# Gated state-space scan times quantized-weight feed-forward, added to the input

A Trainium2 kernel in raw Bass, and a series of changes to it. Each change is traced through the code, then its result is given.

The kernel takes four batches of four 128-token tiles through a normalisation, a projection, a causal convolution and a chunked state-space scan. Each scan output tile is multiplied by a feed-forward output, whose weights are quantized on chip, and added to the input. PE, ACT, DVE, Pool and SP each run their own program, and running semaphore counts order them. The next batch's front work is spread over five shares per tile by `FRONT`, while `START` does the first batch's together with the weights. PSUM banks have fixed roles: 0 and 1 serve the gate, the convolution channels and the feed-forward's first layer, 2 and 3 the weight sums and the scan items, 4 and 5 the transposes and the decay exponents, 6 the step sizes and Mamba output, 7 the rest.

## The inputs

The reference program's inputs, by name, type and shape:

~~~text
L0_attn_hidden_states: float32 [4, 512, 256]
L0_attn_in_proj_w: float32 [1344, 256]
L0_attn_conv_w: float32 [768, 4]
L0_attn_conv_b: float32 [768]
L0_attn_dt_bias: float32 [64]
L0_attn_A_log: float32 [64]
L0_attn_D: float32 [64]
L0_attn_norm_w: float32 [512]
L0_attn_out_proj_w: float32 [256, 512]
L0_ffn_w_gate_up: float32 [2048, 256]
L0_ffn_w_proj: float32 [256, 1024]
~~~

## The kernel

This version passes the check below. Parts that the changes do not touch are left out, as marked.

~~~python
from contextlib import ExitStack
import numpy as np
import concourse.bass as bass
from concourse import mybir
F32 = mybir.dt.float32
F16 = mybir.dt.float16
BF16 = mybir.dt.bfloat16
ALU = mybir.AluOpType
ACT = mybir.ActivationFunctionType
P = 128
BATCH, SEQ, DM = 4, 512, 256
TPB = SEQ // P
TILES = BATCH * TPB
DIN, HEADS, STATE, TAPS = 512, 64, 128, 4
HD = DIN // HEADS
CONV = DIN + 2 * STATE
NCH = CONV // P
CB, CC = NCH - 2, NCH - 1
PROJ = DIN + CONV + HEADS
KT = DM // P
HID = 4 * DM
HALVES = HID // 512
HT = HID // P
GROUP = 64
EPS = 1e-5
EPS32 = float(np.finfo(np.float32).eps)
SIZES = [64, 32, 16, 8, 4, 2, 1]
LV = len(SIZES)
NSEG = LV + 1
SEG_END, SEG_START = LV - 1, LV
E_ALL, E_ONE = NSEG, NSEG + 1
ROUNDS = (NSEG + 2) // 2
DECAYS = range(2), range(2, ROUNDS)
# ... lines 34 to 38 left out
NQ = KT * 2 * HALVES + HT // 2
QR = 4
ITEMS = [[("level", l) for l in range(LV)] + [("off", 0)] * (i > 0) + [("state", 0)] * (i < TPB - 1)
         for i in range(TPB)]
FLAT = [(i, kind, l) for i in range(TPB) for kind, l in ITEMS[i]]
POOL_PRE = {1, 4}
N_ITEMS = len(FLAT)
def is_pre(kind, l):
    return kind == "state" or (kind == "level" and l < LV - 1)
def on_pool(kind, l):
    return kind == "level" and l in POOL_PRE
FIRST_OF = [sum(len(x) for x in ITEMS[:i]) for i in range(TPB + 1)]
PRE_AT = [sum(is_pre(k, l) for _, k, l in FLAT[:n]) for n in range(N_ITEMS + 1)]
PREP_AT = [sum(is_pre(k, l) and on_pool(k, l) for _, k, l in FLAT[:n]) for n in range(N_ITEMS + 1)]
PREV_AT = [PRE_AT[n] - PREP_AT[n] for n in range(N_ITEMS + 1)]
POST_AT = [sum(k != "state" for _, k, _ in FLAT[:n]) for n in range(N_ITEMS + 1)]
ST_AT = [sum(k == "state" for _, k, _ in FLAT[:n]) for n in range(N_ITEMS + 1)]
ITEM_OF_PRE = [n for n in range(N_ITEMS) if is_pre(FLAT[n][1], FLAT[n][2])]
N_PREP, N_PREV, N_POST, N_ST = PREP_AT[-1], PREV_AT[-1], POST_AT[-1], ST_AT[-1]
XR, TR = 4, 5
TURN_H, DOWN = 1, 3
GATE_UP = 2
TURN_Y, MAMBA = [5, 4, 4, 4], [6, 5, 5, 5]
CB_NEXT = 5
SIDE, SHARES = 4, 5
FRONT = {(0, 0): [("turn_x", 0)], (0, 1): [("dt", 0)], (0, 2): [("gate", 0)], (0, 3): [("gate", 1), ("gate", 2)],
         (0, 4): [("gate", 3)],
         (1, 0): [("conv", 0)], (1, 1): [("conv", 1)], (1, 2): [("decays", 0)], (1, 4): [("decays", 1)],
         (2, 0): [("conv", 2)], (2, 1): [("conv", 3)], (2, 2): [("conv", 4)],
         (3, 0): [("conv", 5)], (3, 1): [("back_x", 0), ("back_x", 1)], (3, 3): [("back_x", 2)],
         (3, 4): [("back_x", 3), ("back_b", 0)]}
START = [("turn_x", 0), ("dt", 0), ("gate", 0), ("gate", 1), ("weights", 0), ("gate", 2), ("gate", 3),
         ("weights", 1), ("conv", 0), ("weights", 2), ("conv", 1), ("weights", 3), ("conv", 2), ("weights", 4),
         ("conv", 3), ("weights", 5), ("conv", 4), ("weights", 6), ("conv", 5), ("weights", 7), ("back_x", 0),
         ("back_x", 1), ("weights", 8), ("back_x", 2), ("back_x", 3), ("weights", 9), ("back_b", 0), ("weights", 10),
         ("decays", 0), ("weights", 11), ("decays", 1)]
WF_IN = "wf_even_in", "wf_odd_in"
WEIGHTS_AHEAD = 2
assert [k for part, k in START if part == "weights"] == list(range(NQ))
DT_STEPS = 12
def user_before(n, ring, uses):
    if n >= ring:
        return 0, n - ring
    return 1, max(m for m in range(uses) if m % ring == n % ring)
def constants():
    k = np.arange(P)[:, None]
# ... lines 85 to 94 left out
N_CONST = P * (1 + NSEG + 1 + LV)
def build(nc, x_in, wi_in, wo_in, wf_in, cw_in, cb_in, dtb_in, alog_in, d_in, nw_in, const_in, out):
    with ExitStack() as ctx:
        def sb(name, shape, dt=F32):
            return ctx.enter_context(nc.sbuf_tensor(name, shape, dt))
        def sem(name):
            return ctx.enter_context(nc.semaphore(name))
        bank = [ctx.enter_context(nc.psum_tensor(f"bank{i}", [P, 512], F32)) for i in range(8)]
        GB, UB = bank[0], bank[1]
        SCAN = [bank[2], bank[3]]
        TB = [bank[4], bank[5]]
        MB, OB = bank[6], bank[7]
# ... lines 107 to 119 left out
        def segm(k):
            return cst[:, P * (1 + k):P * (2 + k)]
# ... lines 122 to 166 left out
        hr = sb("hr", [P, 1])
        hhiT = sb("hhiT", [P, HID], F16)
        hloT = sb("hloT", [P, HID], F16)
        wstage = hh[:].rearrange("p a (b c) -> p (a b) c", c=512)
        wabs, wscale, wpos, wneg = (
            buf[:].rearrange("p a c -> p (a c)")[:, 0:QR * 256].bitcast(BF16).rearrange("p (b c) -> p b c", c=512)
            for buf in (yacc, tf, src, res))
        dden = dneg
        fout = sb("fout", [P, 2, DM])
        names = """x0_in xr_in wi_in wo_in wf_even_in wf_odd_in small_in ident_in const_in
            groups_set mhalf_set aexp aneg_set wo_scaled
            q_cast q_abs q_sum q_scale q_pos q_neg q_dir q_hat q_diff q_done
            ln_stats ln_step ln_vareps ln_rstd ln_xn
            xnT_ps xnT_sb xhi_sb xlo_sb
            dt_ps dt_raw dt_neg dt_exp dt_step
            gate_ps gate_silu
            conv_ps conv_a conv_b conv_c conv_d conv_e conv_out
            xnat_ps xnat_sb
            seg_ps seg_exp one_exp g_ps bnat_ps bnat_sb g_diag g_masked xdt_sb coef_sb y_init
# ... lines 186 to 191 left out
        def heads(ap):
            return ap.rearrange("p (h q) -> p h q", q=HD)
        def decay(t4, k):
            e = expo[:, t4, k, :] if isinstance(t4, int) else \
                expo[:, bass.ds(t4, 1), k, :].rearrange("p o h -> p (o h)")
            return spread(e)
        def at_expo(bb, k, n):
            e = expo[:, 0:TPB] if isinstance(bb, int) and bb % 2 == 0 else \
                expo[:, TPB:2 * TPB] if isinstance(bb, int) else expo[:, bass.ds((bb % 2) * TPB, TPB)]
            return e[:, :, k:k + n, :].rearrange("p i k h -> p k i h")
        def spread(ap):
            return ap.unsqueeze(2).to_broadcast([P, HEADS, HD])
        def at_tile(buf, t):
            return buf[:, t, :] if isinstance(t, int) else buf[:, bass.ds(t, 1), :].rearrange("p o n -> p (o n)")
        def at_tiles(buf, t, n):
            return buf[:, t:t + n, :] if isinstance(t, int) else buf[:, bass.ds(t, n), :]
        def tokens(buf, k, t, n):
            return buf[:, k, t:t + n] if isinstance(t, int) else buf[:, k, bass.ds(t, n)]
        block = ctx.enter_context(nc.Block())
        @block.sync
        def _(sp):
            def bcast(v):
                return v.rearrange("(o n) -> o n", o=1).to_broadcast([P, HEADS])
            xr = x_in.rearrange("(t p) d -> p t d", p=P)
            sp.dma_start(xall[:, 0:TPB, :], xr[:, 0:TPB, :]).then_inc(s["x0_in"], 16)
            sp.dma_start(ident, const_in[:, 0:P]).then_inc(s["ident_in"], 16)
            sp.dma_start(wi[:], wi_in.rearrange("(k p) n -> p k n", p=P)).then_inc(s["wi_in"], 16)
            sp.dma_start(dtb[:], bcast(dtb_in)).then_inc(s["small_in"], 16)
            sp.dma_start(aneg[:], bcast(alog_in)).then_inc(s["small_in"], 16)
            sp.dma_start(convw[:], cw_in.rearrange("(c p) k -> p c k", p=P)).then_inc(s["small_in"], 16)
            sp.dma_start(convb[:], cb_in).then_inc(s["small_in"], 16)
            sp.dma_start(normw[:], nw_in).then_inc(s["small_in"], 16)
            sp.dma_start(dskip[:], bcast(d_in)).then_inc(s["small_in"], 16)
            for r in range(2):
                sp.dma_start(wstage[:, 2 * r:2 * r + 2, :], wf_in[:, 2 * r:2 * r + 2, :])\
                    .then_inc(s[WF_IN[r % 2]], 16)
            sp.dma_start(cst[:, P:N_CONST], const_in[:, P:N_CONST]).then_inc(s["const_in"], 16)
            for r in range(2, NQ // 2):
                j = 2 * r % QR
                sp.wait_ge(s["q_abs"], 2 * r + 2 - QR)
                sp.dma_start(wstage[:, j:j + 2, :], wf_in[:, 2 * r:2 * r + 2, :])\
                    .then_inc(s[WF_IN[r % 2]], 16)
            sp.dma_start(wo[:], wo_in.rearrange("(k p) n -> p k n", p=P)).then_inc(s["wo_in"], 16)
            sp.dma_start(xall[:, TPB:TILES, :], xr[:, TPB:TILES, :]).then_inc(s["xr_in"], 16)
            with sp.Fori(0, TILES) as t:
                sp.wait_ge(s["out_ready"], t + 1)
                sp.dma_start(out[bass.ds(t * P, P), :], at_tile(xall, t)).then_inc(s["out_stored"], 16)
            sp.wait_ge(s["out_stored"], 16 * TILES)
        @block.tensor
        def _(pe):
            mm = nc.tensor.matmul
            def front_a(bb):
                pe.wait_ge(s["ln_xn"], bb * TPB + TPB)
                for k in range(KT):
                    for i in range(TPB):
                        last = nc.tensor.transpose(TB[k][:, P * i:P * (i + 1)], xn[:, i, P * k:P * (k + 1)], ident)
                    last.then_inc(s["xnT_ps"], 1)
            def front_dt(bb):
                pe.wait_ge(s["xnT_sb"], bb * KT + KT)
                for i in range(TPB):
                    for k in range(KT):
                        last = mm(MB[:, HEADS * i:HEADS * (i + 1)], xnT[:, k, P * i:P * (i + 1)],
                                  wi[:, k, DIN + CONV:PROJ], start=k == 0, stop=k == KT - 1)
                last.then_inc(s["dt_ps"], 1)
            def front_gate(bb, i):
                if i >= 2:
                    pe.wait_ge(s["gate_silu"], bb * TPB + i - 1)
                for k in range(KT):
                    last = mm(bank[i % 2][:], xnT[:, k, P * i:P * (i + 1)], wi[:, k, 0:DIN],
                              start=k == 0, stop=k == KT - 1)
                last.then_inc(s["gate_ps"], 1)
            def channels(bb, c):
                if c >= 2:
                    pe.wait_ge(s["conv_d"], bb * NCH + c - 1)
                for k in range(KT):
                    last = mm(bank[c % 2][:], wi[:, k, DIN + P * c:DIN + P * (c + 1)], xnT[:, k, :],
                              start=k == 0, stop=k == KT - 1)
                last.then_inc(s["conv_ps"], 1)
            def back_x(bb, i):
                if i >= 2:
                    pe.wait_ge(s["xnat_sb"], bb * TPB + i - 1)
                for c in range(NCH - 2):
                    last = nc.tensor.transpose(TB[i % 2][:, P * c:P * (c + 1)], xcT[:, c, P * i:P * (i + 1)], ident)
                last.then_inc(s["xnat_ps"], 1)
            def back_b(bb):
                pe.wait_ge(s["xnat_sb"], bb * TPB + TPB - 1)
                for i in range(TPB):
                    last = nc.tensor.transpose(TB[0][:, P * i:P * (i + 1)], xcT[:, CB, P * i:P * (i + 1)], ident)
                last.then_inc(s["bnat_ps"], 1)
# ... lines 281 to 290 left out
            def prepare(b, i):
                mm(OB[:, 0:P], xcT[:, CB, P * i:P * (i + 1)], xcT[:, CC, P * i:P * (i + 1)], start=True, stop=True)\
                    .then_inc(s["g_ps"], 1)
            def gate_up(b, i, q):
                if q == 1:
                    pe.wait_ge(s["ffn_h"], b * 2 * TPB + 2 * i + 1)
                for part, (dst, c0) in enumerate(((GB, 0), (UB, HALVES))):
                    n = 0
                    for half in (xhi, xlo):
                        for k in range(KT):
                            last = mm(dst[:], tokens(half, k, (b % 2) * SEQ + P * i, P), wq[:, 2 * HALVES * k + c0 + q, :],
                                      start=n == 0, stop=n == 2 * KT - 1)
                            n += 1
                last.then_inc(s["gu_ps"], 1)
            def scan_item(b, n, first):
                i, kind, l = FLAT[n]
                back, m = user_before(n, 2, N_ITEMS)
                if back == 0 or not first:
                    if FLAT[m][1] == "state":
                        pe.wait_ge(s["state_new"], (b - back) * N_ST + ST_AT[m + 1])
                    else:
                        pe.wait_ge(s["post"], (b - back) * N_POST + POST_AT[m + 1])
                if is_pre(kind, l):
                    if on_pool(kind, l):
                        pe.wait_ge(s["pre_p"], b * N_PREP + PREP_AT[n + 1])
                    else:
                        pe.wait_ge(s["pre_v"], b * N_PREV + PREV_AT[n + 1])
                    rhs = src[:, PRE_AT[n] % XR, :]
                elif kind == "level":
                    rhs = xdt[:, i % 2, :]
                else:
                    pe.wait_ge(s["state_new"], b * N_ST + i)
                    rhs = state[:]
                if kind == "level":
                    if l == 0:
                        pe.wait_ge(s["g_masked"], b * TPB + i + 1)
                    lhs = gmask[:, i % 2, l, :]
                elif kind == "off":
                    lhs = xcT[:, CC, P * i:P * (i + 1)]
                else:
                    lhs = bnat[:, i, :]
                mm(SCAN[n % 2][:], lhs, rhs, start=True, stop=True).then_inc(s["item_ps"], 1)
            def turn_h(t):
                pe.wait_ge(s["h_norm"], t + 1)
                for g in range(2):
                    for j in range(4):
                        c = 4 * g + j
                        last = nc.tensor.transpose(TB[g][:, P * j:P * (j + 1)], hn[:, P * c:P * (c + 1)], ident)
                    last.then_inc(s["hT_ps"], 1)
            def ffn_down(t):
                n = 0
                for g in range(2):
                    pe.wait_ge(s["hlo_sb"], 2 * t + g + 1)
                    for c in range(4 * g, 4 * g + 4):
                        for half in (hhiT, hloT):
                            last = mm(OB[:, 0:DM], half[:, P * c:P * (c + 1)],
                                      wq[:, KT * 2 * HALVES + c // 2, DM * (c % 2):DM * (c % 2 + 1)],
                                      start=n == 0, stop=n == 2 * HT - 1)
                            n += 1
                last.then_inc(s["ffn_ps"], 1)
            def turn_y(t):
                pe.wait_ge(s["hg_sb"], t + 1)
                for c in range(DIN // P):
                    last = nc.tensor.transpose(TB[0][:, P * c:P * (c + 1)], hg[:, P * c:P * (c + 1)], ident)
                last.then_inc(s["hgT_ps"], 1)
            def mamba_down(t):
                pe.wait_ge(s["hgT_sb"], t + 1)
                for c in range(DIN // P):
                    last = mm(MB[:, 0:DM], hgT[:, P * c:P * (c + 1)], wo[:, c, :], start=c == 0, stop=c == DIN // P - 1)
                last.then_inc(s["mamba_ps"], 1)
            def side(bb, i, j, first):
                if i > 0 and j == 0:
                    pe.wait_ge(s["ffn_h"], ((bb - 1) * TPB + i) * 2 + 2)
                for part, k in FRONT.get((i, j), []):
                    if part == "turn_x":
                        front_a(bb)
                    elif part == "dt":
                        if not first:
                            pe.wait_ge(s["mamba_out"], (bb - 1) * TPB - 1)
                        front_dt(bb)
                    elif part == "gate":
                        if k == 0:
                            pe.wait_ge(s["ffn_h"], (bb - 1) * TPB * 2 + 2)
                        front_gate(bb, k)
                    elif part == "conv":
                        channels(bb, k)
                    elif part == "decays":
                        if k == 0:
                            pe.wait_ge(s["dt_step"], (bb + 1) * DT_STEPS)
                        exponents(bb, DECAYS[k])
                    elif part == "back_x":
                        back_x(bb, k)
                    elif part == "back_b":
                        back_b(bb)
            def sequence(b, first, more):
                for i in range(TPB):
                    t = b * TPB + i
                    lo, hi = FIRST_OF[i], FIRST_OF[i + 1]
                    tail = i > 0 or not first
                    if i == 0:
                        pe.wait_ge(s["conv_d"], b * NCH + NCH)
                    elif i == 1 and more:
                        pe.wait_ge(s["gate_silu"], (b + 1) * TPB + TPB)
                    elif more:
                        pe.wait_ge(s["conv_d"], (b + 1) * NCH + (2 if i == 2 else CC))
                    else:
                        pe.wait_ge(s["ffn_h"], t * 2)
                    gate_up(b, i, 0)
                    for n in range(lo, hi):
                        scan_item(b, n, first)
                        if n == lo + TURN_H and tail:
                            if i == 0:
                                pe.wait_ge(s["bnat_sb"], b + 1)
                            elif i == 1 and more:
                                pe.wait_ge(s["xlo_sb"], (b + 2) * KT)
                            elif i == 2 and more:
                                pe.wait_ge(s["seg_exp"], (b + 2) * ROUNDS)
                            turn_h(t - 1)
                        if n == lo + DOWN and tail:
                            pe.wait_ge(s["g_masked"], t + 1)
                            ffn_down(t - 1)
                        if n == lo + GATE_UP:
                            gate_up(b, i, 1)
                        if n == lo + TURN_Y[i] and tail:
                            if i == 0 and more:
                                pe.wait_ge(s["xlo_sb"], (b + 2) * KT)
                            turn_y(t - 1)
                        if n == lo + MAMBA[i] and tail:
                            if i == 0 and more:
                                pe.wait_ge(s["dt_raw"], b + 2)
                            elif i > 1 or not first:
                                pe.wait_ge(s["mamba_out"], t - 1)
                            elif more:
                                pe.wait_ge(s["dt_raw"], 2)
                            mamba_down(t - 1)
                        if more and 0 <= n - lo - SIDE < SHARES - 1:
                            side(b + 1, i, n - lo - SIDE, first)
                        if n == lo + CB_NEXT and i < TPB - 1:
                            if tail:
                                pe.wait_ge(s["ffn_out"], t)
                            else:
                                pe.wait_ge(s["g_masked"], 1)
                            prepare(b, i + 1)
                    if more:
                        side(b + 1, i, SHARES - 1, first)
                if more:
                    pe.wait_ge(s["ffn_out"], (b + 1) * TPB - 1)
                    pe.wait_ge(s["conv_out"], (b + 2) * NCH)
                    prepare(b + 1, 0)
            def weights(c):
                pe.wait_ge(s["q_abs"], c + 1)
                if c >= 2:
                    pe.wait_ge(s["q_scale"], c - 1)
                mm(SCAN[c % 2][:], groups[:], wabs[:, c % QR, :], start=True, stop=True).then_inc(s["q_sum"], 1)
            pe.wait_ge(s["ident_in"], 16)
            for part, k in START:
                if part == "turn_x":
                    front_a(0)
                elif part == "dt":
                    pe.wait_ge(s["wi_in"], 16)
                    front_dt(0)
                elif part == "gate":
                    front_gate(0, k)
                elif part == "weights":
                    if k == 0:
                        pe.wait_ge(s["groups_set"], 3)
                    weights(k)
                elif part == "conv":
                    if k == 0:
                        pe.wait_ge(s["gate_silu"], TPB)
                    channels(0, k)
                elif part == "back_x":
                    if k == 0:
                        pe.wait_ge(s["xlo_sb"], KT)
                        pe.wait_ge(s["conv_out"], CB)
                    back_x(0, k)
                elif part == "back_b":
                    pe.wait_ge(s["conv_out"], CB + 1)
                    back_b(0)
                elif part == "decays":
                    if k == 0:
                        pe.wait_ge(s["bnat_sb"], 1)
                        pe.wait_ge(s["dt_step"], DT_STEPS)
                        pe.wait_ge(s["const_in"], 16)
                    exponents(0, DECAYS[k])
            pe.wait_ge(s["conv_out"], NCH)
            prepare(0, 0)
            pe.wait_ge(s["q_done"], NQ)
            pe.wait_ge(s["wo_scaled"], DIN // P)
            sequence(0, True, True)
# ... lines 481 to 486 left out
            turn_y(TILES - 1)
            pe.wait_ge(s["mamba_out"], TILES - 1)
            mamba_down(TILES - 1)
        @block.scalar
        def _(act):
            def run(out_ap, in_ap, func, name, **kw):
                nc.scalar.activation(out_ap, in_ap, func, **kw).then_inc(s[name], 1)
            def front_a(bb):
                for k in range(KT):
                    act.wait_ge(s["xnT_ps"], bb * KT + k + 1)
                    run(xnT[:, k, :], TB[k][:], ACT.Copy, "xnT_sb")
                    run(tokens(xhi, k, (bb % 2) * SEQ, SEQ), TB[k][:], ACT.Copy, "xhi_sb", scale=XS2)
            def front_dt(bb):
                act.wait_ge(s["dt_neg"], bb + 1)
                run(dexp[:], dneg[:], ACT.Exp, "dt_exp")
            def front_gate(bb, i):
                act.wait_ge(s["gate_ps"], bb * TPB + i + 1)
                run(at_tile(sgate, (bb % 2) * TPB + i), bank[i % 2][:], ACT.Silu, "gate_silu")
            def taps(bb, c):
                act.wait_ge(s["conv_ps"], bb * NCH + c + 1)
                if c >= 2:
                    act.wait_ge(s["conv_out"], bb * NCH + c - 1)
                run(ca[:, c % 2, :], bank[c % 2][:], ACT.Identity, "conv_a",
                    scale=convw[:, c, 3:4], bias=convb[:, c:c + 1])
                run(cb[:, c % 2, 1:SEQ], bank[c % 2][:, 0:SEQ - 1], ACT.Copy, "conv_b", scale=convw[:, c, 2:3])
            def conv_silu(bb, c):
                act.wait_ge(s["conv_e"], bb * NCH + c + 1)
                run(xcT[:, c, :], ca[:, c % 2, :], ACT.Silu, "conv_out")
            def back_x(bb, i):
                act.wait_ge(s["xnat_ps"], bb * TPB + i + 1)
                run(xnat[:, i, :], TB[i % 2][:], ACT.Copy, "xnat_sb")
            def back_b(bb):
                act.wait_ge(s["bnat_ps"], bb + 1)
                run(bnat[:].rearrange("p i n -> p (i n)"), TB[0][:], ACT.Copy, "bnat_sb")
            def exponents(bb, rounds):
                for r in rounds:
                    n = min(2, NSEG + 1 - 2 * r)
                    act.wait_ge(s["seg_ps"], bb * ROUNDS + r + 1)
                    run(at_expo(bb, 2 * r, n), TB[r % 2][:, 0:n * TPB * HEADS].rearrange(
                        "p (k i h) -> p k i h", i=TPB, h=HEADS), ACT.Exp, "seg_exp")
                if r == 1:
                    run(at_expo(bb, E_ONE, 1), da_all[:].unsqueeze(1), ACT.Exp, "one_exp")
            def half(b, i, q):
                t = b * TPB + i
                act.wait_ge(s["gu_ps"], t * 2 + q + 1)
                run(tf[:, q, :], GB[:], ACT.Silu, "ffn_silu", scale=1.0 / XS2)
            def norm_h(b, i):
                t = b * TPB + i
                act.wait_ge(s["ffn_h"], t * 2 + 2)
                run(hn, h, ACT.Square, "h_sumsq", accum_out=hss[:])
                act.wait_ge(s["h_sumsq"], t + 1)
                k = XS2 / HS2
                run(hv[:], hss[:], ACT.Copy, "h_var", scale=k * k / HID / XS2 ** 2, bias=EPS32 * k * k)
            def scale_h(b, i):
                t = b * TPB + i
                act.wait_ge(s["h_rstd"], t + 1)
                run(hn, h, ACT.Copy, "h_norm", scale=hr[:])
            def split_h(t):
                for g in range(2):
                    act.wait_ge(s["hT_ps"], t * 2 + g + 1)
                    run(hhiT[:, 512 * g:512 * (g + 1)], TB[g][:], ACT.Copy, "hhi_sb")
            def norm_y(t):
                act.wait_ge(s["hg_sb"], t + 1)
                run(hgT[:], hg[:], ACT.Square, "hg_sumsq", accum_out=hgss[:])
                act.wait_ge(s["hg_sumsq"], t + 1)
                run(hgv[:], hgss[:], ACT.Copy, "hg_var", scale=1.0 / DIN, bias=EPS)
            def ffn_out(t, i, behind):
                act.wait_ge(s["ffn_ps"], t + 1)
                if behind:
                    act.wait_ge(s["out_ready"], t - 1)
                run(fout[:, i % 2, :], OB[:, 0:DM], ACT.Silu, "ffn_out", scale=1.0 / HS2)
            def turn_y(t):
                act.wait_ge(s["hgT_ps"], t + 1)
                run(hgT[:], TB[0][:], ACT.Copy, "hgT_sb")
            def side(bb, i, j):
                for part, k in FRONT.get((i, j), []):
                    if part == "turn_x":
                        front_a(bb)
                    elif part == "gate":
                        front_gate(bb, k)
                    elif part == "conv":
                        taps(bb, k)
                    elif part == "decays":
                        exponents(bb, DECAYS[k])
                    elif part == "back_x":
                        if k == 0:
                            act.wait_ge(s["y_init"], bb * TPB)
                        back_x(bb, k)
                    elif part == "back_b":
                        back_b(bb)
                    if part == "gate" and k == 1:
                        front_dt(bb)
                for part, k in FRONT.get((i, j - 1), []):
                    if part == "conv":
                        if k == CC:
                            act.wait_ge(s["item_ps"], bb * N_ITEMS)
                        conv_silu(bb, k)
            def sequence(b, first, more):
                for i in range(TPB):
                    t = b * TPB + i
                    tail = i > 0 or not first
                    half(b, i, 0)
                    if tail:
                        split_h(t - 1)
                    half(b, i, 1)
                    if tail:
                        ffn_out(t - 1, i - 1, i > 2 or not first)
                        norm_y(t - 1)
                    if i > 0:
                        turn_y(t - 1)
                    for j in range(SHARES):
                        if more:
                            side(b + 1, i, j)
                        if i == 0 and j == 0 and tail:
                            turn_y(t - 1)
                        if j == 1:
                            norm_h(b, i)
                        if j == 2:
                            scale_h(b, i)
            def weights(c):
                if c % 2 == 0:
                    act.wait_ge(s[WF_IN[c // 2 % 2]], c // 4 * 16 + 16)
                if c >= QR:
                    act.wait_ge(s["q_sum"], c - QR + 1)
                run(wq[:, c, :], wstage[:, c % QR, :], ACT.Copy, "q_cast")
                run(wabs[:, c % QR, :], wstage[:, c % QR, :], ACT.Abs, "q_abs")
            for part, k in START:
                if part == "turn_x":
                    front_a(0)
                elif part == "dt":
                    act.wait_ge(s["small_in"], 16 * 6)
                    run(aneg[:], aneg[:], ACT.Exp, "aexp")
                    front_dt(0)
# ... lines 620 to 646 left out
        def _(pool):
            tt = nc.gpsimd.tensor_tensor
            def rsqrt(v, r, n_var, n_rstd, count):
                pool.wait_ge(s[n_var], count)
                tt(r, v, mhalf[:, 0:v.shape[1]], ALU.pow).then_inc(s[n_rstd], 1)
            def front_a(bb):
                rsqrt(vareps[:], rstd[:], "ln_vareps", "ln_rstd", bb + 1)
            def conv_add(bb, c):
                pool.wait_ge(s["conv_d"], bb * NCH + c + 1)
                tt(ca[:, c % 2, 1:SEQ], ca[:, c % 2, 1:SEQ], cb[:, c % 2, 1:SEQ], ALU.add).then_inc(s["conv_e"], 1)
            def pre(b, n, first):
# ... lines 658 to 667 left out
            def start_y(b, i):
                t = b * TPB + i
                pool.wait_ge(s["coef_sb"], t + 1)
                pool.wait_ge(s["xnat_sb"], t + 1)
                tt(heads(yacc[:, i % 2, :]), heads(xnat[:, i, :]), spread(coef[:, i % 2, :]),
                   ALU.mult).then_inc(s["y_init"], 1)
            def gate_y(t, i, gates):
                tt(hg[:], yacc[:, i % 2, :], at_tile(sgate, gates), ALU.mult).then_inc(s["hg_sb"], 1)
            def norm_y(t, i):
                rsqrt(hgv[:], hgr[:, i % 2:i % 2 + 1], "hg_var", "hg_rstd", t + 1)
            def join(t, i):
                pool.wait_ge(s["mamba_out"], t + 1)
                tt(at_tile(xall, t), at_tile(xall, t), fout[:, i % 2, :], ALU.add).then_inc(s["out_ready"], 1)
            def side(bb, i, j):
                for part, k in FRONT.get((i, j), []):
                    if part == "conv":
                        conv_add(bb, k)
            def sequence(b, first, more):
                for i in range(TPB):
# ... lines 687 to 692 left out
                    for n in range(lo, hi):
# ... lines 694 to 703 left out
                            pool.wait_ge(s["post"], b * N_POST + r + 1)
                            if n == lo:
                                pool.wait_ge(s["y_init"], t + 1)
                            else:
                                pool.wait_ge(s["y_add"], b * N_POST + r)
                            tt(yacc[:, i % 2, :], yacc[:, i % 2, :], res[:, r % TR, :], ALU.add)\
                                .then_inc(s["y_add"], 1)
                        if n == lo and tail:
                            gate_y(t - 1, i - 1, (b % 2) * TPB + i - 1 if i > 0 else ((b + 1) % 2) * TPB + TPB - 1)
                        if n == lo + TURN_Y[i] and tail:
                            norm_y(t - 1, i - 1)
                        if n == lo + 7 and tail:
                            join(t - 1, i - 1)
                        if n == lo + 1 and i == 0 and more:
                            front_a(b + 1)
                        if more and 0 <= n - lo - SIDE < SHARES - 1:
                            side(b + 1, i, n - lo - SIDE)
                        if n == lo + SIDE + 1:
                            rsqrt(hv[:], hr[:], "h_var", "h_rstd", t + 1)
                    if more:
                        side(b + 1, i, SHARES - 1)
# ... lines 725 to 728 left out
            for part, k in START:
                if part == "conv":
                    conv_add(0, k)
                elif part == "weights":
# ... lines 733 to 736 left out
                    tt(wpos[:, j, :], wpos[:, j, :], wscale[:, j, :], ALU.mult).then_inc(s["q_hat"], 1)
            pool.wait_ge(s["xr_in"], 16)
            sequence(0, True, True)
            with pool.Fori(1, BATCH - 1) as b:
# ... lines 741 to 746 left out
        def _(dve):
            v = nc.vector
            stt = v.scalar_tensor_tensor
            def front_stats(bb):
                for i in range(TPB):
                    v.bn_stats(stats[:, i, :], at_tile(xall, bb * TPB + i)).then_inc(s["ln_stats"], 1)
            def front_var(bb):
                dve.wait_ge(s["ln_stats"], bb * TPB + TPB)
                step = [0]
                def chain(ins):
                    step[0] += 1
                    ins.then_inc(s["ln_step"], 1)
                    dve.wait_ge(s["ln_step"], bb * 6 + step[0])
                mean, gap, spread_ = meanvar[:, :, 0], meanvar[:, :, 1], meanvar[:, :, 2]
                chain(v.tensor_tensor(mean, stats[:, :, 1], stats[:, :, 4], ALU.add))
                chain(v.tensor_scalar(mean, mean, 0.5, None, ALU.mult))
                chain(v.tensor_tensor(gap, stats[:, :, 1], stats[:, :, 4], ALU.subtract))
                chain(v.tensor_tensor(gap, gap, gap, ALU.mult))
                chain(v.tensor_tensor(spread_, stats[:, :, 2], stats[:, :, 5], ALU.add))
                chain(stt(spread_, gap, DM / 4.0, spread_, ALU.mult, ALU.add))
                v.tensor_scalar(vareps[:], spread_, 1.0 / DM, EPS, ALU.mult, ALU.add).then_inc(s["ln_vareps"], 1)
            def front_xn(bb):
                dve.wait_ge(s["ln_rstd"], bb + 1)
                for i in range(TPB):
                    v.tensor_scalar(xn[:, i, :], at_tile(xall, bb * TPB + i), meanvar[:, i, 0:1], rstd[:, i:i + 1],
                                    ALU.subtract, ALU.mult).then_inc(s["ln_xn"], 1)
            def front_xlo(bb):
                for k in range(KT):
                    dve.wait_ge(s["xhi_sb"], bb * KT + k + 1)
                    stt(tokens(xlo, k, (bb % 2) * SEQ, SEQ), TB[k][:], XS2, tokens(xhi, k, (bb % 2) * SEQ, SEQ),
                        ALU.mult, ALU.subtract).then_inc(s["xlo_sb"], 1)
            def front_dt(bb):
                dve.wait_ge(s["dt_ps"], bb + 1)
                v.tensor_tensor(dtraw[:], MB[:, 0:TPB * HEADS].rearrange("p (i h) -> p i h", h=HEADS),
                                dtb[:].unsqueeze(1).to_broadcast([P, TPB, HEADS]), ALU.add).then_inc(s["dt_raw"], 1)
                dve.wait_ge(s["dt_raw"], bb + 1)
                stt(dneg[:], dtraw[:], -1.0, dtraw[:], ALU.mult, ALU.min).then_inc(s["dt_neg"], 1)
# ... lines 784 to 836 left out
            def half(b, i, q):
                t = b * TPB + i
                dve.wait_ge(s["ffn_silu"], t * 2 + q + 1)
                v.tensor_tensor(h[:, 512 * q:512 * (q + 1)], tf[:, q, :], UB[:], ALU.mult).then_inc(s["ffn_h"], 1)
            def split_h(t):
                for g in range(2):
                    dve.wait_ge(s["hhi_sb"], t * 2 + g + 1)
                    v.tensor_tensor(hloT[:, 512 * g:512 * (g + 1)], TB[g][:], hhiT[:, 512 * g:512 * (g + 1)],
                                    ALU.subtract).then_inc(s["hlo_sb"], 1)
            def mamba_out(t, i):
                dve.wait_ge(s["hg_rstd"], t + 1)
                dve.wait_ge(s["ffn_out"], t + 1)
                dve.wait_ge(s["mamba_ps"], t + 1)
                stt(fout[:, i % 2, :], MB[:, 0:DM], hgr[:, i % 2:i % 2 + 1], fout[:, i % 2, :],
                    ALU.mult, ALU.mult).then_inc(s["mamba_out"], 1)
            def side(bb, i, j):
                for part, k in FRONT.get((i, j), []):
                    if part == "turn_x":
                        front_xlo(bb)
                    elif part == "dt":
                        front_dt(bb)
                    elif part == "conv":
                        conv_taps(bb, k)
            def sequence(b, first, more):
                for i in range(TPB):
# ... lines 862 to 873 left out
                    for n in range(lo, hi):
# ... lines 875 to 882 left out
                            v.tensor_tensor(state[:], SCAN[n % 2][:], state[:], ALU.add).then_inc(s["state_new"], 1)
                        else:
                            e = SEG_START if kind == "off" else (E_ONE if l == LV - 1 else l)
                            r = POST_AT[n]
                            back, before = user_before(r, TR, N_POST)
                            if back == 0 or not first:
                                dve.wait_ge(s["y_add"], (b - back) * N_POST + before + 1)
                            v.tensor_tensor(heads(res[:, r % TR, :]), heads(SCAN[n % 2][:]),
                                            decay((b % 2) * TPB + i, e), ALU.mult).then_inc(s["post"], 1)
                        if n == lo:
                            if tail:
                                dve.wait_ge(s["h_norm"], t)
                            half(b, i, 0)
                        if n == lo + TURN_H + 1 and tail:
                            split_h(t - 1)
                        if n == lo and i == 0 and more:
                            front_var(b + 1)
                        if n == lo + GATE_UP + 1:
                            half(b, i, 1)
                        if n == lo + GATE_UP and i == 0 and more:
                            front_xn(b + 1)
                        if n == lo + MAMBA[i] + 1 and tail:
                            mamba_out(t - 1, i - 1)
                        if more and 0 <= n - lo - SIDE < SHARES - 1:
                            side(b + 1, i, n - lo - SIDE)
                        if more and i == 1 and n < lo + 5:
                            dt_steps(b + 1, 2 + 2 * (n - lo), 4 + 2 * (n - lo))
                        if n == lo + CB_NEXT + 1 and i < TPB - 1:
                            prepare(b, i + 1)
                    if more:
                        side(b + 1, i, SHARES - 1)
# ... lines 914 to 918 left out
            def weight_signs(c):
                j = c % QR
                dve.wait_ge(s["q_sum"], c + 1)
                if c >= QR:
                    dve.wait_ge(s["q_done"], c - QR + 1)
                v.tensor_scalar(wscale[:, j, :], SCAN[c % 2][:], 1.0 / GROUP, 1e-8, ALU.mult, ALU.max)\
                    .then_inc(s["q_scale"], 1)
# ... lines 926 to 928 left out
            def weight_values(c):
                j = c % QR
                dve.wait_ge(s["q_hat"], c + 1)
                v.tensor_tensor(wpos[:, j, :], wpos[:, j, :], wq[:, c, :], ALU.subtract).then_inc(s["q_diff"], 1)
                dve.wait_ge(s["q_diff"], c + 1)
                v.tensor_tensor(wq[:, c, :], wq[:, c, :], wpos[:, j, :], ALU.add).then_inc(s["q_done"], 1)
            v.memset(groups[:], 0.0).then_inc(s["groups_set"], 1)
            dve.wait_ge(s["groups_set"], 1)
            for g in range(P // GROUP):
                at = slice(GROUP * g, GROUP * (g + 1))
                v.memset(groups[at, at], 1.0).then_inc(s["groups_set"], 1)
            dve.wait_ge(s["x0_in"], 16)
            for part, k in START:
                if part == "turn_x":
# ... lines 943 to 946 left out
                elif part == "dt":
                    dve.wait_ge(s["small_in"], 16 * 6)
                    front_dt(0)
                    dve.wait_ge(s["aexp"], 1)
# ... lines 951 to 961 left out
            weight_values(NQ - 1)
            dve.wait_ge(s["const_in"], 16)
            dve.wait_ge(s["wo_in"], 16)
            for c in range(DIN // P):
                v.tensor_scalar(wo[:, c, :], wo[:, c, :], normw[:, c:c + 1], None, ALU.mult).then_inc(s["wo_scaled"], 1)
            dve.wait_ge(s["xr_in"], 16)
            prepare(0, 0)
            sequence(0, True, True)
# ... lines 970 to 974 left out
def kernel(**inputs):
# ... lines 976 to 996 left out
    for name, v in arrays.items():
        v = np.ascontiguousarray(v)
        maps[f"in_{name}"] = v
        aps.append(nc.dram_tensor(f"in_{name}", v.shape, mybir.dt.from_np(v.dtype), kind="ExternalInput").ap())
    o = nc.dram_tensor("out_0", (BATCH * SEQ, DM), F32, kind="ExternalOutput").ap()
# ... lines 1002 to 1005 left out
~~~

## The check

Each version is built for the chip and then run in the instruction-level simulator with its race detector on. The run must end, and the outputs must be finite and agree with the reference within bounds. A version can fail by a data race (a PSUM bank conflict among them), a semaphore race, a deadlock, NaN or inf, wrong values, a read of memory that it has not written, or a refusal by the build. The simulator fills memory that was never written with NaN and refuses most reads of bytes that still belong to an earlier tile.

## Change 1, to the kernel above

~~~diff
--- before.py
+++ after.py
@@ -63,9 +63,9 @@
 SIDE, SHARES = 4, 5
 FRONT = {(0, 0): [("turn_x", 0)], (0, 1): [("dt", 0)], (0, 2): [("gate", 0)], (0, 3): [("gate", 1), ("gate", 2)],
          (0, 4): [("gate", 3)],
-         (1, 0): [("conv", 0)], (1, 1): [("conv", 1)], (1, 2): [("decays", 0)], (1, 4): [("decays", 1)],
-         (2, 0): [("conv", 2)], (2, 1): [("conv", 3)], (2, 2): [("conv", 4)],
-         (3, 0): [("conv", 5)], (3, 1): [("back_x", 0), ("back_x", 1)], (3, 3): [("back_x", 2)],
+         (1, 1): [("conv", 0)], (1, 2): [("conv", 1), ("decays", 0)], (1, 4): [("decays", 1)],
+         (2, 1): [("conv", 2)], (2, 2): [("conv", 3)], (2, 3): [("conv", 4)],
+         (3, 1): [("conv", 5)], (3, 2): [("back_x", 0), ("back_x", 1)], (3, 3): [("back_x", 2)],
          (3, 4): [("back_x", 3), ("back_b", 0)]}
 START = [("turn_x", 0), ("dt", 0), ("gate", 0), ("gate", 1), ("weights", 0), ("gate", 2), ("gate", 3),
          ("weights", 1), ("conv", 0), ("weights", 2), ("conv", 1), ("weights", 3), ("conv", 2), ("weights", 4),
~~~

The change edits `FRONT` so that the next batch's `conv` parts and `back_x` 0 and 1 run one share later in tiles 1 to 3. Two things are to be checked: whether `back_x` reads channels 0 to 3 of `xcT` only after their `conv_silu`, and whether the scalar engine's `item_ps` wait before `conv_silu` of `CC` can always be met.

PE calls `side` after items `lo + 4` to `lo + 7` and once after the loop. `back_x` 0 and 1, now in share (3, 2), wait for nothing themselves. In share (3, 0), however, `side` waits for `ffn_h` of tile 3's second half, which DVE raises after ACT's `half(b, 3, 1)`. ACT runs each `conv_silu` one share after its `conv`, so channels 0 to 4 finish at (1, 2), (1, 3), (2, 2), (2, 3) and (2, 4). All stand ahead of that `half` in ACT's queue, a strict FIFO by the Trainium skill's PSUM page. Channels 0 to 3 are written before `back_x` reads them.

`CC` is at (3, 1), so ACT meets its `item_ps` wait at (3, 2), asking for all of batch `b`'s items. The last is `lo + 7` of tile 3; it needs `post` of `lo + 5` and `state_new` from tile 2. Pool's `rsqrt` at `lo + 5` needs `norm_h`, which ACT ran in share 1. PE's next side wait after `CC`'s own, in `back_x` 2, follows the last item, and `h_norm` is awaited only in the next tile. No circle closes.

Verdict: it passes the check.

Result: the version passed the check.

## Change 2, to the kernel above

~~~diff
--- before.py
+++ after.py
@@ -58,14 +58,14 @@
 XR, TR = 4, 5
 TURN_H, DOWN = 1, 3
 GATE_UP = 2
-TURN_Y, MAMBA = [5, 4, 4, 4], [6, 5, 5, 5]
+TURN_Y, MAMBA = 4, 5
 CB_NEXT = 5
 SIDE, SHARES = 4, 5
-FRONT = {(0, 0): [("turn_x", 0)], (0, 1): [("dt", 0)], (0, 2): [("gate", 0)], (0, 3): [("gate", 1), ("gate", 2)],
-         (0, 4): [("gate", 3)],
-         (1, 0): [("conv", 0)], (1, 1): [("conv", 1)], (1, 2): [("decays", 0)], (1, 4): [("decays", 1)],
-         (2, 0): [("conv", 2)], (2, 1): [("conv", 3)], (2, 2): [("conv", 4)],
-         (3, 0): [("conv", 5)], (3, 1): [("back_x", 0), ("back_x", 1)], (3, 3): [("back_x", 2)],
+FRONT = {(0, 1): [("turn_x", 0)], (0, 2): [("dt", 0), ("gate", 0)], (0, 3): [("gate", 1)],
+         (0, 4): [("gate", 2), ("gate", 3)],
+         (1, 0): [("conv", 0)], (1, 1): [("conv", 1)], (1, 3): [("decays", 0)], (1, 4): [("decays", 1)],
+         (2, 0): [("conv", 2)], (2, 1): [("conv", 3)], (2, 3): [("conv", 4)],
+         (3, 0): [("conv", 5)], (3, 1): [("back_x", 0)], (3, 2): [("back_x", 1)], (3, 3): [("back_x", 2)],
          (3, 4): [("back_x", 3), ("back_b", 0)]}
 START = [("turn_x", 0), ("dt", 0), ("gate", 0), ("gate", 1), ("weights", 0), ("gate", 2), ("gate", 3),
          ("weights", 1), ("conv", 0), ("weights", 2), ("conv", 1), ("weights", 3), ("conv", 2), ("weights", 4),
@@ -261,7 +261,7 @@
                               start=k == 0, stop=k == KT - 1)
                 last.then_inc(s["gate_ps"], 1)
             def channels(bb, c):
-                if c >= 2:
+                if 2 <= c < CB:
                     pe.wait_ge(s["conv_d"], bb * NCH + c - 1)
                 for k in range(KT):
                     last = mm(bank[c % 2][:], wi[:, k, DIN + P * c:DIN + P * (c + 1)], xnT[:, k, :],
@@ -366,7 +366,7 @@
                         front_a(bb)
                     elif part == "dt":
                         if not first:
-                            pe.wait_ge(s["mamba_out"], (bb - 1) * TPB - 1)
+                            pe.wait_ge(s["mamba_out"], (bb - 1) * TPB)
                         front_dt(bb)
                     elif part == "gate":
                         if k == 0:
@@ -411,17 +411,13 @@
                             ffn_down(t - 1)
                         if n == lo + GATE_UP:
                             gate_up(b, i, 1)
-                        if n == lo + TURN_Y[i] and tail:
-                            if i == 0 and more:
-                                pe.wait_ge(s["xlo_sb"], (b + 2) * KT)
+                        if n == lo + TURN_Y and tail:
                             turn_y(t - 1)
-                        if n == lo + MAMBA[i] and tail:
-                            if i == 0 and more:
+                        if n == lo + MAMBA and tail:
+                            if i == 1 and more:
                                 pe.wait_ge(s["dt_raw"], b + 2)
                             elif i > 1 or not first:
                                 pe.wait_ge(s["mamba_out"], t - 1)
-                            elif more:
-                                pe.wait_ge(s["dt_raw"], 2)
                             mamba_down(t - 1)
                         if more and 0 <= n - lo - SIDE < SHARES - 1:
                             side(b + 1, i, n - lo - SIDE, first)
@@ -458,6 +454,8 @@
                 elif part == "conv":
                     if k == 0:
                         pe.wait_ge(s["gate_silu"], TPB)
+                    if k == CB:
+                        pe.wait_ge(s["conv_d"], CB)
                     channels(0, k)
                 elif part == "back_x":
                     if k == 0:
@@ -592,13 +590,10 @@
                     if tail:
                         ffn_out(t - 1, i - 1, i > 2 or not first)
                         norm_y(t - 1)
-                    if i > 0:
                         turn_y(t - 1)
                     for j in range(SHARES):
                         if more:
                             side(b + 1, i, j)
-                        if i == 0 and j == 0 and tail:
-                            turn_y(t - 1)
                         if j == 1:
                             norm_h(b, i)
                         if j == 2:
@@ -710,9 +705,9 @@
                                 .then_inc(s["y_add"], 1)
                         if n == lo and tail:
                             gate_y(t - 1, i - 1, (b % 2) * TPB + i - 1 if i > 0 else ((b + 1) % 2) * TPB + TPB - 1)
-                        if n == lo + TURN_Y[i] and tail:
+                        if n == lo + TURN_Y and tail:
                             norm_y(t - 1, i - 1)
-                        if n == lo + 7 and tail:
+                        if n == lo + MAMBA + 2 and tail:
                             join(t - 1, i - 1)
                         if n == lo + 1 and i == 0 and more:
                             front_a(b + 1)
@@ -901,7 +896,7 @@
                             half(b, i, 1)
                         if n == lo + GATE_UP and i == 0 and more:
                             front_xn(b + 1)
-                        if n == lo + MAMBA[i] + 1 and tail:
+                        if n == lo + MAMBA + 1 and tail:
                             mamba_out(t - 1, i - 1)
                         if more and 0 <= n - lo - SIDE < SHARES - 1:
                             side(b + 1, i, n - lo - SIDE)
~~~

The change makes `TURN_Y` and `MAMBA` single numbers, moves several `FRONT` parts, and drops or alters waits in `channels`, `side` and `sequence`. Two things are to be checked: whether every reader of `bank[c % 2]` is done before `channels` rewrites it for `CB` and `CC`, and whether `mamba_down` and `front_dt` write `MB` only after its previous contents are read.

`CB` is 4 and `CC` is 5, so `channels` waits for neither. `conv_d` is the count by which the starting kernel frees a bank. In `START` the new wait for `CB` covers channels 0 to 3, the last users of banks 0 and 1. In `side`, `CB` follows `scan_item` `lo + 7` of tile 2, which waits for `post` of `lo + 5`; DVE's queue has `conv_taps` of channel 2, with its `conv_d`, at `lo + 4`, ahead of that post. `CC`, at (3, 0), follows the `ffn_h` wait for both halves of tile 3, whose own `gate_up` waited for `conv_d` of channels 0 to 4. Both banks are free.

`MB` is written by `mamba_down` at `lo + 5` and by `front_dt` after `lo + 6` of tile 0. `front_dt` waits for `mamba_out` `4b`, which counts tile `4b - 1`, written one item earlier. In the first batch its `xnT_sb` count lies behind `front_xn(1)`, queued after DVE's `front_dt(0)`. While a batch follows, tile 1's `mamba_down` waits for `dt_raw` `b + 2`, that `front_dt`'s read; the others wait for `mamba_out` `t - 1`. Each write finds `MB` read. The `xlo_sb` wait dropped before tile 0's `turn_y` is not missed, since `turn_x` now follows `mamba_down`, which waited for `hgT_sb`.

Verdict: it passes the check.

Result: the version passed the check.

## Change 3, on top of change 2

~~~diff
--- before.py
+++ after.py
@@ -72,7 +72,6 @@
          ("conv", 3), ("weights", 5), ("conv", 4), ("weights", 6), ("conv", 5), ("weights", 7), ("back_x", 0),
          ("back_x", 1), ("weights", 8), ("back_x", 2), ("back_x", 3), ("weights", 9), ("back_b", 0), ("weights", 10),
          ("decays", 0), ("weights", 11), ("decays", 1)]
-WF_IN = "wf_even_in", "wf_odd_in"
 WEIGHTS_AHEAD = 2
 assert [k for part, k in START if part == "weights"] == list(range(NQ))
 DT_STEPS = 12
@@ -173,7 +172,7 @@
             for buf in (yacc, tf, src, res))
         dden = dneg
         fout = sb("fout", [P, 2, DM])
-        names = """x0_in xr_in wi_in wo_in wf_even_in wf_odd_in small_in ident_in const_in
+        names = """x0_in xr_in wi_in wo_in wf_in small_in ident_in const_in
             groups_set mhalf_set aexp aneg_set wo_scaled
             q_cast q_abs q_sum q_scale q_pos q_neg q_dir q_hat q_diff q_done
             ln_stats ln_step ln_vareps ln_rstd ln_xn
@@ -222,15 +221,11 @@
             sp.dma_start(convb[:], cb_in).then_inc(s["small_in"], 16)
             sp.dma_start(normw[:], nw_in).then_inc(s["small_in"], 16)
             sp.dma_start(dskip[:], bcast(d_in)).then_inc(s["small_in"], 16)
-            for r in range(2):
-                sp.dma_start(wstage[:, 2 * r:2 * r + 2, :], wf_in[:, 2 * r:2 * r + 2, :])\
-                    .then_inc(s[WF_IN[r % 2]], 16)
+            sp.dma_start(wstage, wf_in[:, 0:QR, :]).then_inc(s["wf_in"], 16)
             sp.dma_start(cst[:, P:N_CONST], const_in[:, P:N_CONST]).then_inc(s["const_in"], 16)
-            for r in range(2, NQ // 2):
-                j = 2 * r % QR
-                sp.wait_ge(s["q_abs"], 2 * r + 2 - QR)
-                sp.dma_start(wstage[:, j:j + 2, :], wf_in[:, 2 * r:2 * r + 2, :])\
-                    .then_inc(s[WF_IN[r % 2]], 16)
+            for r in range(1, NQ // QR):
+                sp.wait_ge(s["q_abs"], QR * r)
+                sp.dma_start(wstage, wf_in[:, QR * r:QR * (r + 1), :]).then_inc(s["wf_in"], 16)
             sp.dma_start(wo[:], wo_in.rearrange("(k p) n -> p k n", p=P)).then_inc(s["wo_in"], 16)
             sp.dma_start(xall[:, TPB:TILES, :], xr[:, TPB:TILES, :]).then_inc(s["xr_in"], 16)
             with sp.Fori(0, TILES) as t:
@@ -599,8 +594,8 @@
                         if j == 2:
                             scale_h(b, i)
             def weights(c):
-                if c % 2 == 0:
-                    act.wait_ge(s[WF_IN[c // 2 % 2]], c // 4 * 16 + 16)
+                if c % QR == 0:
+                    act.wait_ge(s["wf_in"], c // QR * 16 + 16)
                 if c >= QR:
                     act.wait_ge(s["q_sum"], c - QR + 1)
                 run(wq[:, c, :], wstage[:, c % QR, :], ACT.Copy, "q_cast")
~~~

The change loads `wstage` with one DMA per `QR` weight chunks instead of one per two, and counts all loads on a single semaphore, `wf_in`. Two things are to be checked: whether at most one load counted on `wf_in` is in flight at any wait, and whether the `q_abs` wait covers every read of all `QR` slices before a reload.

`NQ` is 12 and `QR` is 4, so SP issues three loads of four chunks. The second and third stand behind `sp.wait_ge(s["q_abs"], QR * r)`, for 4 and 8. ACT reaches `q_abs` 4 only after passing `wf_in` 16 at chunk 0, and `q_abs` 8 only after passing 32 at chunk 4. When load `r` is issued, every earlier load has therefore delivered its full 16, and the next 16 can come from load `r` alone. The thresholds 16, 32 and 48 each mean that the load about to be read has landed, with one load in flight.

In `weights`, each chunk's slice is read twice, first by the `q_cast` copy and then by the `q_abs` one, in ACT's FIFO order. A count of `QR * r` thus ends both reads of all four slices of load `r - 1`. The version it starts from frees its slices by the same counter. The chain also advances: chunk 4's other wait is `q_sum` 1, which PE raises from chunk 0, and `q_abs` 4 needs only the first load.

Verdict: it passes the check.

Result: the version passed the check.

## Change 4, on top of change 1

~~~diff
--- before.py
+++ after.py
@@ -57,7 +57,7 @@
 N_PREP, N_PREV, N_POST, N_ST = PREP_AT[-1], PREV_AT[-1], POST_AT[-1], ST_AT[-1]
 XR, TR = 4, 5
 TURN_H, DOWN = 1, 3
-GATE_UP = 2
+GATE_UP = 0, 3
 TURN_Y, MAMBA = [5, 4, 4, 4], [6, 5, 5, 5]
 CB_NEXT = 5
 SIDE, SHARES = 4, 5
@@ -261,7 +261,7 @@
                               start=k == 0, stop=k == KT - 1)
                 last.then_inc(s["gate_ps"], 1)
             def channels(bb, c):
-                if c >= 2:
+                if 2 <= c < CB:
                     pe.wait_ge(s["conv_d"], bb * NCH + c - 1)
                 for k in range(KT):
                     last = mm(bank[c % 2][:], wi[:, k, DIN + P * c:DIN + P * (c + 1)], xnT[:, k, :],
@@ -359,7 +359,7 @@
                     last = mm(MB[:, 0:DM], hgT[:, P * c:P * (c + 1)], wo[:, c, :], start=c == 0, stop=c == DIN // P - 1)
                 last.then_inc(s["mamba_ps"], 1)
             def side(bb, i, j, first):
-                if i > 0 and j == 0:
+                if i > 0 and j == 1:
                     pe.wait_ge(s["ffn_h"], ((bb - 1) * TPB + i) * 2 + 2)
                 for part, k in FRONT.get((i, j), []):
                     if part == "turn_x":
@@ -387,17 +387,18 @@
                     t = b * TPB + i
                     lo, hi = FIRST_OF[i], FIRST_OF[i + 1]
                     tail = i > 0 or not first
-                    if i == 0:
-                        pe.wait_ge(s["conv_d"], b * NCH + NCH)
-                    elif i == 1 and more:
-                        pe.wait_ge(s["gate_silu"], (b + 1) * TPB + TPB)
-                    elif more:
-                        pe.wait_ge(s["conv_d"], (b + 1) * NCH + (2 if i == 2 else CC))
-                    else:
-                        pe.wait_ge(s["ffn_h"], t * 2)
-                    gate_up(b, i, 0)
                     for n in range(lo, hi):
                         scan_item(b, n, first)
+                        if n == lo + GATE_UP[0]:
+                            if i == 0:
+                                pe.wait_ge(s["conv_d"], b * NCH + NCH)
+                            elif i == 1 and more:
+                                pe.wait_ge(s["gate_silu"], (b + 1) * TPB + TPB)
+                            elif more:
+                                pe.wait_ge(s["conv_d"], (b + 1) * NCH + (2 if i == 2 else CC))
+                            else:
+                                pe.wait_ge(s["ffn_h"], t * 2)
+                            gate_up(b, i, 0)
                         if n == lo + TURN_H and tail:
                             if i == 0:
                                 pe.wait_ge(s["bnat_sb"], b + 1)
@@ -409,7 +410,7 @@
                         if n == lo + DOWN and tail:
                             pe.wait_ge(s["g_masked"], t + 1)
                             ffn_down(t - 1)
-                        if n == lo + GATE_UP:
+                        if n == lo + GATE_UP[1]:
                             gate_up(b, i, 1)
                         if n == lo + TURN_Y[i] and tail:
                             if i == 0 and more:
@@ -458,6 +459,8 @@
                 elif part == "conv":
                     if k == 0:
                         pe.wait_ge(s["gate_silu"], TPB)
+                    if k == CB:
+                        pe.wait_ge(s["conv_d"], CB)
                     channels(0, k)
                 elif part == "back_x":
                     if k == 0:
@@ -889,7 +892,7 @@
                                 dve.wait_ge(s["y_add"], (b - back) * N_POST + before + 1)
                             v.tensor_tensor(heads(res[:, r % TR, :]), heads(SCAN[n % 2][:]),
                                             decay((b % 2) * TPB + i, e), ALU.mult).then_inc(s["post"], 1)
-                        if n == lo:
+                        if n == lo + GATE_UP[0] + 1:
                             if tail:
                                 dve.wait_ge(s["h_norm"], t)
                             half(b, i, 0)
@@ -897,9 +900,9 @@
                             split_h(t - 1)
                         if n == lo and i == 0 and more:
                             front_var(b + 1)
-                        if n == lo + GATE_UP + 1:
+                        if n == lo + GATE_UP[1] + 1:
                             half(b, i, 1)
-                        if n == lo + GATE_UP and i == 0 and more:
+                        if n == lo + 2 and i == 0 and more:
                             front_xn(b + 1)
                         if n == lo + MAMBA[i] + 1 and tail:
                             mamba_out(t - 1, i - 1)
~~~

The change moves both `gate_up` calls and their `half` calls to later scan items, shifts an `ffn_h` wait to share 1, and replaces the `conv_d` wait in `channels` for `CB` and `CC` with one in `START`. Two things are to be checked: whether `channels` in `side` rewrites `bank[c % 2]` only after its readers finish, and whether each `gate_up` finds `GB` and `UB` already read.

In tile 2, PE issues the next batch's channels 2, 3 and 4 in shares 1, 2 and 3, after items `lo + 5`, `lo + 6` and `lo + 7`. Channels 2 and 4 both use bank 0. Under `2 <= c < CB` channel 4 waits for nothing, and channel 3 waited only for `conv_d` of channels 0 and 1. Item `lo + 7` waits for `post` of `lo + 5`, which DVE raises before it calls `side` for share 1, where `conv_taps` of channel 2 stands. `prepare`'s `ffn_out` wait is met before ACT enters its shares. ACT's `taps` for channel 2 waits on `conv_ps`, which puts it behind channel 2's matmul and not ahead of channel 4's. PE can overwrite bank 0 before that tap reads it. `CC` at (3, 1) and `START` are covered, by `ffn_h` and by `conv_d` 4.

The first `gate_up` of tiles 0 to 3 waits for `conv_d` 6, `gate_silu` 4, `conv_d` 2 and `conv_d` 5 of the batch concerned, or, in tiles 1 to 3 of the last batch, for `ffn_h` `t * 2`. The second waits for `ffn_h` `t * 2 + 1`. `GB` and `UB` hold; bank 0 under channel 4 does not.

Verdict: it fails with a data race.

Result: the version failed with a data race.

~~~text
PsumBankConflict: PSUM bank conflict (core 0): Activation READ(bank0) and the earlier PE WRITE(bank0) both use PSUM bank 0, partitions 0-31, and nothing orders them: the earlier instruction is PE instruction #261 and engine Activation is only synchronized with PE instructions through #254. Two engines may not access one 2048-byte PSUM bank within the same 32-partition quadrant at the same time, reads included and whether or not their bytes overlap (here partitions 0-127 on PE and 0-127 on Activation): the bank is one single-ported RAM per partition and the hardware does not arbitrate. On trn2 the NEFF runs to completion and NRT reports TRAINIUM_NC_ERROR_TYPE_PSUM_COLLISION (NRT_EXEC_COMPLETED_WITH_ERR, code 1004), a colliding read can return corrupted data and a colliding Activation or DVE write is mostly dropped; measured for every pairing of a PE write, an Activation read or write and a DVE read or write in one block, clean across quadrants and across banks. Order the two with a semaphore wait, or put them on different banks. (neuron-cc's scheduler fences such pairs, in a pass concourse does not run; Tile serializes the accesses to each PSUM bank.)
[cut]
~~~

## Change 5, on top of change 2

~~~diff
--- before.py
+++ after.py
@@ -72,7 +72,6 @@
          ("conv", 3), ("weights", 5), ("conv", 4), ("weights", 6), ("conv", 5), ("weights", 7), ("back_x", 0),
          ("back_x", 1), ("weights", 8), ("back_x", 2), ("back_x", 3), ("weights", 9), ("back_b", 0), ("weights", 10),
          ("decays", 0), ("weights", 11), ("decays", 1)]
-WF_IN = "wf_even_in", "wf_odd_in"
 WEIGHTS_AHEAD = 2
 assert [k for part, k in START if part == "weights"] == list(range(NQ))
 DT_STEPS = 12
@@ -173,7 +172,7 @@
             for buf in (yacc, tf, src, res))
         dden = dneg
         fout = sb("fout", [P, 2, DM])
-        names = """x0_in xr_in wi_in wo_in wf_even_in wf_odd_in small_in ident_in const_in
+        names = """x0_in xr_in wi_in wo_in wf_in small_in ident_in const_in
             groups_set mhalf_set aexp aneg_set wo_scaled
             q_cast q_abs q_sum q_scale q_pos q_neg q_dir q_hat q_diff q_done
             ln_stats ln_step ln_vareps ln_rstd ln_xn
@@ -223,14 +222,12 @@
             sp.dma_start(normw[:], nw_in).then_inc(s["small_in"], 16)
             sp.dma_start(dskip[:], bcast(d_in)).then_inc(s["small_in"], 16)
             for r in range(2):
-                sp.dma_start(wstage[:, 2 * r:2 * r + 2, :], wf_in[:, 2 * r:2 * r + 2, :])\
-                    .then_inc(s[WF_IN[r % 2]], 16)
+                sp.dma_start(wstage[:, 2 * r:2 * r + 2, :], wf_in[:, 2 * r:2 * r + 2, :]).then_inc(s["wf_in"], 16)
             sp.dma_start(cst[:, P:N_CONST], const_in[:, P:N_CONST]).then_inc(s["const_in"], 16)
             for r in range(2, NQ // 2):
                 j = 2 * r % QR
                 sp.wait_ge(s["q_abs"], 2 * r + 2 - QR)
-                sp.dma_start(wstage[:, j:j + 2, :], wf_in[:, 2 * r:2 * r + 2, :])\
-                    .then_inc(s[WF_IN[r % 2]], 16)
+                sp.dma_start(wstage[:, j:j + 2, :], wf_in[:, 2 * r:2 * r + 2, :]).then_inc(s["wf_in"], 16)
             sp.dma_start(wo[:], wo_in.rearrange("(k p) n -> p k n", p=P)).then_inc(s["wo_in"], 16)
             sp.dma_start(xall[:, TPB:TILES, :], xr[:, TPB:TILES, :]).then_inc(s["xr_in"], 16)
             with sp.Fori(0, TILES) as t:
@@ -600,7 +597,7 @@
                             scale_h(b, i)
             def weights(c):
                 if c % 2 == 0:
-                    act.wait_ge(s[WF_IN[c // 2 % 2]], c // 4 * 16 + 16)
+                    act.wait_ge(s["wf_in"], c // 2 * 16 + 16)
                 if c >= QR:
                     act.wait_ge(s["q_sum"], c - QR + 1)
                 run(wq[:, c, :], wstage[:, c % QR, :], ACT.Copy, "q_cast")
~~~

The change replaces the two semaphores that count the `wstage` loads by a single `wf_in`, keeping two-chunk DMAs and scaling the scalar engine's threshold to match. Two things are to be checked: whether each `wf_in` threshold reached in `weights` implies that the pair about to be read has fully landed, and whether each reload's `q_abs` wait covers the last read of the slices it overwrites.

`NQ` is 12, so SP issues six two-chunk loads, all counted on `wf_in`. Loads 0 and 1 leave SP with no wait between them, so both can be in flight when ACT, at chunk 0, waits for `wf_in` 16. The Trainium skill's DMA page says that a DMA's increments come from up to 16 engines finishing independently, and that a later DMA's early increments can fill an earlier one's count. Ten from load 0 and six from load 1 also make 16. ACT can then run `q_cast` on slice 0 while part of load 0 is still under way. Chunk 2's wait for 32 is exposed too, since load 2 needs only `q_abs` 2 and can overlap load 1; the wait for 16 comes first.

Loads 2 to 5 wait for `q_abs` 2, 4, 6 and 8 and overwrite slices 0-1, 2-3, 0-1 and 2-3. Their last readers are chunks 0-1, 2-3, 4-5 and 6-7, and each chunk's `q_abs` read follows its `q_cast` read in ACT's FIFO. Reuse of the slices holds, but the count does not say which load arrived.

Verdict: it fails with a semaphore race.

Result: the version failed with a semaphore race.

~~~text
SemaphoreRace: Activation (I-1729) waits for semaphore $104 wf_in >= 16, which can be met by SP (I-61) (incremented it to 16) and also by SP (I-62) (incremented it to 32): on hardware the wait may pass after either.
~~~

## Change 6, on top of change 1

~~~diff
--- before.py
+++ after.py
@@ -57,7 +57,7 @@
 N_PREP, N_PREV, N_POST, N_ST = PREP_AT[-1], PREV_AT[-1], POST_AT[-1], ST_AT[-1]
 XR, TR = 4, 5
 TURN_H, DOWN = 1, 3
-GATE_UP = 2
+GATE_UP = 0, 3
 TURN_Y, MAMBA = [5, 4, 4, 4], [6, 5, 5, 5]
 CB_NEXT = 5
 SIDE, SHARES = 4, 5
@@ -261,7 +261,7 @@
                               start=k == 0, stop=k == KT - 1)
                 last.then_inc(s["gate_ps"], 1)
             def channels(bb, c):
-                if c >= 2:
+                if 2 <= c < CB:
                     pe.wait_ge(s["conv_d"], bb * NCH + c - 1)
                 for k in range(KT):
                     last = mm(bank[c % 2][:], wi[:, k, DIN + P * c:DIN + P * (c + 1)], xnT[:, k, :],
@@ -359,7 +359,7 @@
                     last = mm(MB[:, 0:DM], hgT[:, P * c:P * (c + 1)], wo[:, c, :], start=c == 0, stop=c == DIN // P - 1)
                 last.then_inc(s["mamba_ps"], 1)
             def side(bb, i, j, first):
-                if i > 0 and j == 0:
+                if i > 0 and j == 1:
                     pe.wait_ge(s["ffn_h"], ((bb - 1) * TPB + i) * 2 + 2)
                 for part, k in FRONT.get((i, j), []):
                     if part == "turn_x":
@@ -387,17 +387,18 @@
                     t = b * TPB + i
                     lo, hi = FIRST_OF[i], FIRST_OF[i + 1]
                     tail = i > 0 or not first
-                    if i == 0:
-                        pe.wait_ge(s["conv_d"], b * NCH + NCH)
-                    elif i == 1 and more:
-                        pe.wait_ge(s["gate_silu"], (b + 1) * TPB + TPB)
-                    elif more:
-                        pe.wait_ge(s["conv_d"], (b + 1) * NCH + (2 if i == 2 else CC))
-                    else:
-                        pe.wait_ge(s["ffn_h"], t * 2)
-                    gate_up(b, i, 0)
                     for n in range(lo, hi):
                         scan_item(b, n, first)
+                        if n == lo + GATE_UP[0]:
+                            if i == 0:
+                                pe.wait_ge(s["conv_d"], b * NCH + NCH)
+                            elif i == 1 and more:
+                                pe.wait_ge(s["gate_silu"], (b + 1) * TPB + TPB)
+                            elif more:
+                                pe.wait_ge(s["conv_d"], (b + 1) * NCH + (2 if i == 2 else CC))
+                            else:
+                                pe.wait_ge(s["ffn_h"], t * 2)
+                            gate_up(b, i, 0)
                         if n == lo + TURN_H and tail:
                             if i == 0:
                                 pe.wait_ge(s["bnat_sb"], b + 1)
@@ -409,7 +410,7 @@
                         if n == lo + DOWN and tail:
                             pe.wait_ge(s["g_masked"], t + 1)
                             ffn_down(t - 1)
-                        if n == lo + GATE_UP:
+                        if n == lo + GATE_UP[1]:
                             gate_up(b, i, 1)
                         if n == lo + TURN_Y[i] and tail:
                             if i == 0 and more:
@@ -889,7 +890,7 @@
                                 dve.wait_ge(s["y_add"], (b - back) * N_POST + before + 1)
                             v.tensor_tensor(heads(res[:, r % TR, :]), heads(SCAN[n % 2][:]),
                                             decay((b % 2) * TPB + i, e), ALU.mult).then_inc(s["post"], 1)
-                        if n == lo:
+                        if n == lo + GATE_UP[0] + 1:
                             if tail:
                                 dve.wait_ge(s["h_norm"], t)
                             half(b, i, 0)
@@ -897,9 +898,9 @@
                             split_h(t - 1)
                         if n == lo and i == 0 and more:
                             front_var(b + 1)
-                        if n == lo + GATE_UP + 1:
+                        if n == lo + GATE_UP[1] + 1:
                             half(b, i, 1)
-                        if n == lo + GATE_UP and i == 0 and more:
+                        if n == lo + 2 and i == 0 and more:
                             front_xn(b + 1)
                         if n == lo + MAMBA[i] + 1 and tail:
                             mamba_out(t - 1, i - 1)
~~~

The change moves both `gate_up` calls and their `half` calls to later scan items, shifts an `ffn_h` wait to share 1, and limits the `conv_d` wait in `channels` to `c` below `CB`. Two things are to be checked: whether `GB` and `UB` are fully read before each moved `gate_up`, and whether `channels` for `CB` and `CC` rewrites `bank[c % 2]` only after its readers finish, in `START` and `side`.

The first `gate_up` of tiles 0 to 3 waits for `conv_d` 6, `gate_silu` 4, `conv_d` 2 and `conv_d` 5 of the batch concerned, or, in tiles 1 to 3 of the last batch, for `ffn_h` `t * 2`. The second, at `lo + 3`, waits for `ffn_h` `t * 2 + 1`, raised after ACT read `GB` and DVE read `UB`. Both banks are read in time.

In `START`, PE's order is conv 2, weights 4, conv 3, weights 5, conv 4. Channels 2 and 4 share bank 0, and channel 4 now has no wait. Channel 3 asked only for `conv_d` 2, channels 0 and 1. `weights(5)` asks for `q_scale` 4, of chunk 3, and `q_abs` 6; taking `WEIGHTS_AHEAD = 2` as how far ACT runs ahead, its chunk 5 falls at `("weights", 3)`, in front of `("conv", 2)`. Nothing ties PE to ACT's `conv_b` read of channel 2, so channel 4's matmul can write bank 0 during it, which the Trainium skill's PSUM page calls a collision that corrupts reads.

`side` has the same hole in tile 2, channels 2 and 4 at shares 1 and 3, but `START` runs first.

Verdict: it fails with a data race.

Result: the version failed with a data race.

~~~text
PsumBankConflict: PSUM bank conflict (core 0): PE WRITE(bank0) and the earlier Activation READ(bank0) both use PSUM bank 0, partitions 0-31, and nothing orders them: the earlier instruction is Activation instruction #29 and engine PE is only synchronized with Activation instructions through #27. Two engines may not access one 2048-byte PSUM bank within the same 32-partition quadrant at the same time, reads included and whether or not their bytes overlap (here partitions 0-127 on Activation and 0-127 on PE): the bank is one single-ported RAM per partition and the hardware does not arbitrate. On trn2 the NEFF runs to completion and NRT reports TRAINIUM_NC_ERROR_TYPE_PSUM_COLLISION (NRT_EXEC_COMPLETED_WITH_ERR, code 1004), a colliding read can return corrupted data and a colliding Activation or DVE write is mostly dropped; measured for every pairing of a PE write, an Activation read or write and a DVE read or write in one block, clean across quadrants and across banks. Order the two with a semaphore wait, or put them on different banks. (neuron-cc's scheduler fences such pairs, in a pass concourse does not run; Tile serializes the accesses to each PSUM bank.)
[cut]
~~~
